# A change to a kernel

A Trainium2 kernel in raw Bass. Each change is traced through the code before it is run; then its result is given, and at the end why.

## The inputs

From the reference program:

~~~python
kernel_name = 'mk_xattn_seq_d4_seqx_r4_b0dc74'
~~~

The reference program's inputs, by name, type and shape:

~~~text
x: float32 [4, 512, 512]
ctx_2048: float32 [4, 1024, 512]
mask_BxS2_bf1: bool [4, 1024]
L0_xattn_ln1_w: float32 [512]
L0_xattn_ln1_b: float32 [512]
L0_xattn_ln2_w: float32 [512]
L0_xattn_ln2_b: float32 [512]
L0_xattn_maa_x: float32 [512]
L0_xattn_maa_w1: float32 [512, 160]
L0_xattn_maa_w2: float32 [5, 32, 512]
L0_xattn_maa_stack: float32 [5, 512]
L0_xattn_time_decay: float32 [512]
L0_xattn_decay_w1: float32 [512, 64]
L0_xattn_decay_w2: float32 [64, 512]
L0_xattn_faaaa: float32 [32, 16]
L0_xattn_Wr: float32 [512, 512]
L0_xattn_Wk: float32 [512, 512]
L0_xattn_Wv: float32 [512, 512]
L0_xattn_Wg: float32 [512, 512]
L0_xattn_Wo: float32 [512, 512]
L0_xattn_gn_w: float32 [512]
L0_xattn_gn_b: float32 [512]
L0_xattn_ffn_maa_k: float32 [512]
L0_xattn_ffn_maa_r: float32 [512]
L0_xattn_ffn_Wk: float32 [512, 512]
L0_xattn_ffn_Wr: float32 [512, 512]
L0_xattn_ffn_Wv: float32 [512, 512]
L1_xattn_ln1_w: float32 [512]
L1_xattn_ln1_b: float32 [512]
L1_xattn_ln2_w: float32 [512]
L1_xattn_ln2_b: float32 [512]
L1_xattn_maa_x: float32 [512]
L1_xattn_maa_w1: float32 [512, 160]
L1_xattn_maa_w2: float32 [5, 32, 512]
L1_xattn_maa_stack: float32 [1, 5, 512]
L1_xattn_time_decay: float32 [512]
L1_xattn_td_w1: float32 [512, 64]
L1_xattn_td_w2: float32 [64, 512]
L1_xattn_u: float32 [32, 16, 1]
L1_xattn_Wr: float32 [512, 512]
L1_xattn_Wk: float32 [512, 512]
L1_xattn_Wv: float32 [512, 512]
L1_xattn_Wg: float32 [512, 512]
L1_xattn_Wo: float32 [512, 512]
L1_xattn_gn_w: float32 [512]
L1_xattn_gn_b: float32 [512]
L1_xattn_ffn_maa_k: float32 [512]
L1_xattn_ffn_maa_r: float32 [512]
L1_xattn_Wfk: float32 [512, 512]
L1_xattn_Wfr: float32 [512, 512]
L1_xattn_Wfv: float32 [512, 512]
L2_xattn_ln1_w: float32 [512]
L2_xattn_ln1_b: float32 [512]
L2_xattn_ln2_w: float32 [512]
L2_xattn_ln2_b: float32 [512]
L2_xattn_maa_x: float32 [512]
L2_xattn_maa_w1: float32 [512, 160]
L2_xattn_maa_w2: float32 [5, 32, 512]
L2_xattn_maa_stack: float32 [1, 5, 512]
L2_xattn_time_decay: float32 [512]
L2_xattn_td_w1: float32 [512, 64]
L2_xattn_td_w2: float32 [64, 512]
L2_xattn_u: float32 [32, 16, 1]
L2_xattn_Wr: float32 [512, 512]
L2_xattn_Wk: float32 [512, 512]
L2_xattn_Wv: float32 [512, 512]
L2_xattn_Wg: float32 [512, 512]
L2_xattn_Wo: float32 [512, 512]
L2_xattn_gn_w: float32 [512]
L2_xattn_gn_b: float32 [512]
L2_xattn_ffn_maa_k: float32 [512]
L2_xattn_ffn_maa_r: float32 [512]
L2_xattn_Wfk: float32 [512, 512]
L2_xattn_Wfr: float32 [512, 512]
L2_xattn_Wfv: float32 [512, 512]
L3_xattn_Wq: float32 [512, 512]
L3_xattn_Wk: float32 [512, 512]
L3_xattn_Wv: float32 [512, 512]
L3_xattn_Wo: float32 [512, 512]
L3_xattn_ln_gamma: float32 [512]
L3_xattn_ln_beta: float32 [512]
L3_xattn_gate: float32 [1]
~~~

## The kernel

This version passes the check below. Parts that the changes do not touch are left out, as marked.

~~~python
from contextlib import ExitStack
import numpy as np
import concourse.bass as bass
from concourse import mybir
F32 = mybir.dt.float32
U8 = mybir.dt.uint8
ALU = mybir.AluOpType
ACT = mybir.ActivationFunctionType
AX_X = mybir.AxisListType.X
P = 128
LAYERS = 3
B, T, E, H = 4, 512, 512, 32
S = E // H
KT = E // P
CHUNKS = 2
TC = T // CHUNKS
COLS = B * TC
HALF = COLS // 2
HB = B // 2
DM, DD = 32, 64
STREAMS = 5
EPS = 1e-5
JH = 8
STEPS = S + 1
AH = 16
AD = E // AH
SK = 1024
ST = SK // P
TT = T // P
HPT = P // AD
SCALE = AD ** -0.5
SQ = SK // 4
LN1W, LN1B, MAAX, PARS1 = 0, 4, 8, 12
MAAS, LN2W, LN2B, FMK, FMR, TDEC, UCOL, GNW, GNB, PARS = 0, 20, 24, 28, 32, 36, 52, 68, 84, 100
W1_AT, W2_AT, TD1_AT, TD2_AT, SMALL = 0, 640, 3200, 3712, 4224
SLOT = KT * E
WK, WV, WR, WG, WO, WFR, WFK, WFV = range(8)
NW = 8
NSLOT = 2
SLOT_LOADS = NW // NSLOT
ORDER = ["k", "v", "r", "w", "g"]
FAN = {"k": 0, "w": 1, "v": 2, "r": 3, "g": 4}
M_MIX, M_ACC, M_MEAN1, M_RSTD1, M_WFV, M_CHUNK = 0, 40, (48, 49, 50, 51), (52, 53), 68, 76
M_WO, M_MEAN2, M_RSTD2 = (54, 55, 56, 57, 58, 61, 62, 64), (59, 60, 65, 66), (63, 67)
J_W1, J_PROJ, J_GSUM, J_GVAR, J_VAR1, J_WFK, J_CHUNK = 0, 4, 48, 49, (50, 51), 62, 70
J_VAR2, J_WFR = (52, 55), (53, 54, 56, 57, 58, 59, 60, 61)
RING = 4
GQ = 4
J_AT = {"k": J_PROJ, "v": J_PROJ + 8, "r": J_PROJ + 16, "td": J_PROJ + 24, "w": J_PROJ + 28, "g": J_PROJ + 36}
CONSTS = 5
X_STORED = 16 * (1 + 2 * LAYERS * CHUNKS)
AT_CONSTS = 1
UNITS = KT * TT
A_Q, A_VAR, A_K, A_T, A_PER = (0, 1, 3, 4), 2, 5, 13, 13 + HPT * UNITS
D_MEAN, D_RSTD, D_V, D_UNIT, D_WO, D_PER = 0, 2, 4, 12, 12 + (HPT + 1) * UNITS, 16 + (HPT + 1) * UNITS
A_HEAD = HPT * UNITS
class Count:
    def __init__(self, sem, per, credit=0):
        self.sem, self.per, self.credit, self.n = sem, per, credit, 0
    def inc(self, instruction, by=1):
        self.n += by
        instruction.then_inc(self.sem, by)
    def at(self, turn, n):
        return turn * self.per + (n + self.credit)
    def close(self):
        assert self.n == self.per, (self.sem, self.n, self.per)
def build(nc, a):
    ctx = ExitStack()
    with ctx:
        mem = ctx.enter_context(nc.sbuf_tensor("mem", [P, 47416], F32))
        psum = ctx.enter_context(nc.psum_tensor("psum", [P, 8, 512], F32))
        def sb(name, shape, dt=F32):
            return ctx.enter_context(nc.sbuf_tensor(name, shape, dt))
        def sem(name):
            return ctx.enter_context(nc.semaphore(name))
        def view(at, pattern=None, size=None, **dims):
            v = mem[:, at:at + size]
            return v.rearrange(pattern, **dims) if pattern else v
        x = view(0, "p (k b t) -> p k b t", 4096, k=KT, b=B)
        hm = {s: view(4096 + 4096 * n, "p (i t) -> p i t", 4096, i=S) for n, s in enumerate("krwvg")}
# ... lines 81 to 84 left out
        th_b = view(4096 * 5 + COLS, None, COLS)
        tdh = view(4096 * 5 + 2 * COLS, None, COLS)
        xl = view(4096 * 3, "p (k b t) -> p k b t", 4096, k=KT, b=B)
        xl_sq = view(4096 * 5, "p (k b t) -> p k b t", 4096, k=KT, b=B)
        A = 4096 * 6
        xa = view(A, "p (k b t) -> p k b t", KT * B * (TC + 1), k=KT, b=B)
        sx = view(A + 4112, "p (k b t) -> p k b t", 4096, k=KT, b=B)
        mix = [view(A + at, "p (k b t) -> p k b t", 4096, k=KT, b=B) for at in (12336, 8224)]
        ROW = JH * (TC + 1)
# ... lines 94 to 103 left out
        att = hm["v"]
# ... lines 105 to 109 left out
        R = A + 18744
# ... lines 111 to 123 left out
        w1 = small[:, W1_AT:W1_AT + 640].rearrange("p (k f) -> p k f", k=KT)
# ... lines 125 to 127 left out
        def par(at, n=0):
            return pars[:, at + n:at + n + 1]
        def par1(at, n=0):
            return pars1[:, at + n:at + n + 1]
        def bank_m(n):
            return psum[:, n % RING, :]
        def bank_j(n):
            return psum[:, RING + n % RING, :]
# ... lines 136 to 146 left out
        m_full = Count(sem("m_full"), M_CHUNK, M_CHUNK)
        m_free = Count(sem("m_free"), M_CHUNK, RING)
        j_full = Count(sem("j_full"), J_CHUNK, J_CHUNK)
        j_free = Count(sem("j_free"), J_CHUNK, RING)
# ... lines 151 to 187 left out
            def __init__(self, turn, m, j, halves, channels, tiles, halves0, channels0, src, diff, squares):
                self.turn, self.src, self.diff, self.squares = turn, src, diff, squares
                self.m_full, self.m_free = m
                self.j_full, self.j_free = j
                self.sq, self.rstd = halves
                self.xn, self.xa, self.sx = channels
                self.mean, self.spread, self.var = tiles
                self.halves0, self.channels0 = halves0, channels0
            def half_at(self, n):
                return self.halves0 + n + 1
            def channel_at(self, n, k):
                return self.channels0 + KT * n + k + 1
            def xn_at(self, n, k):
                return self.halves0 * (KT - 1) + (KT - 1) * n + k + 1
        def norm1(it):
            return Norm(it, (m_full, m_free), (j_full, j_free), (sq_ready, rstd_ready), (xn_ready, xa_ready, sx_ready), (M_MEAN1, M_RSTD1, J_VAR1),
                        0, 2 * KT, xl, xl, xl_sq)
        def norm2(it):
            return Norm(it, (m_full, m_free), (j_full, j_free), (sq_ready, rstd_ready), (xn_ready, xa_ready, sx_ready), (M_MEAN2, M_RSTD2, J_VAR2),
                        2, 0, x, mix[0], mix[1])
        def norm_first():
            return Norm(0, (first_m_full, first_m_free), (first_j_full, first_j_free), (first_sq, first_rstd), (first_xn, first_xa, first_sx),
                        ((0, 1, 2, 3), (4, 5), (0, 1)), 0, 0, xl, xl, xl_sq)
# ... lines 211 to 253 left out
        def bank_a(n):
            return psum[:, 4 + n % 2, :]
        def bank_d(n):
            return psum[:, 6 + n % 2, :]
        def banks_s(n):
            return psum[:, 2 * (n % 2):2 * (n % 2) + 2, :]
        def d_head(u, h):
            return D_UNIT + (HPT + 1) * u + h
        def half(t, n):
            return t[:, :, HB * n:HB * n + HB, :]
        def half2(t, n):
            return half(t, n).rearrange("p k b t -> p k (b t)")
        def over(t, n):
            return t.rearrange("p (o c) -> p o c", o=1).broadcast_to((P, n, t.shape[1]))
        def kv_free(engine, it, step):
            if step >= 4:
                jh, n = (step - 4) // STEPS, (step - 4) % STEPS
                if n == S:
                    engine.wait_ge(m_full.sem, m_full.at(it, M_ACC + RING * jh + RING))
                else:
                    engine.wait_ge(acc_done.sem, acc_done.at(it, jh * S + n + 1))
# ... lines 275 to 280 left out
            def x_half(to, chunk, n):
                return to[chunk].rearrange("p (k b t) -> p k b t", k=KT, b=B)[:, :, HB * n:HB * n + HB, :]
# ... lines 283 to 289 left out
            def load_context(b):
                sp.dma_start(an.rearrange("p k s -> p (k s)"), a["ctx"][bass.ds(b, 1), :, :].rearrange("o p n -> (o p) n")).then_inc(cx_loaded, 16)
            def load_mask(b):
                sp.dma_start(mask_u, a["mask"][bass.ds(b, 1), :].broadcast_to((P, SK))).then_inc(mask_loaded, 16)
# ... lines 294 to 297 left out
                    def load_weight(n):
                        tiles, end = used_by[n - NSLOT] if n >= NSLOT else used_by[n - NSLOT + NW]
                        sp.wait_ge(tiles.sem, tiles.at(it, end if n >= NSLOT else end - tiles.per))
                        src = a["big"][layer, n] if last else a["big"][bass.ds(layer, 1), n, :, :].rearrange("o p n -> (o p) n")
                        sp.dma_start(ring[n % NSLOT], src).then_inc(slot_loaded[n % NSLOT], 16)
# ... lines 303 to 346 left out
            def load_x(to, b, loaded):
                for c in range(CHUNKS):
                    sp.dma_start(to[:, :, c * TC:(c + 1) * TC],
                                 a["xs"][c].rearrange("p (k b t) -> p k b t", k=KT, b=B)[:, :, bass.ds(b, 1), :].rearrange("p k o t -> p k (o t)")).then_inc(loaded, 16)
# ... lines 351 to 353 left out
            def batch_traffic(b, last):
                after = None if last else sp.snap(b + 1)
                sp.wait_ge(out_stored, b * 16 + 16)
                load_x(ay, b, ay_loaded)
                if not last:
                    sp.wait_ge(d_free.sem, d_free.at(b, D_V + ST))
                    load_context(after)
                    load_mask(after)
                    load_x(xq, after, xq_loaded)
                sp.wait_ge(d_free.sem, d_free.at(b, D_PER))
                sp.dma_start(a["out"][bass.ds(b, 1), :, :].rearrange("o p n -> (o p) n"), ay.rearrange("p k t -> p (k t)")).then_inc(out_stored, 16)
# ... lines 365 to 369 left out
        def _(pe):
# ... lines 371 to 374 left out
            def norm_tile(norm, n):
                pe.wait_ge(norm.m_free.sem, norm.m_free.at(norm.turn, n + 1 - RING))
                return bank_m(n)
            def means(norm, n):
                for b in range(HB * n, HB * n + HB):
                    t = norm_tile(norm, norm.mean[b])
                    for k in range(KT):
                        last = mm(t[:, 0:TC], ones[:], norm.src[:, k, b, :], start=k == 0, stop=k == KT - 1)
                    norm.m_full.inc(last)
            def variances(norm, n):
                pe.wait_ge(norm.sq.sem, norm.sq.at(norm.turn, norm.half_at(n)))
                pe.wait_ge(norm.j_free.sem, norm.j_free.at(norm.turn, norm.var[n] + 1 - RING))
                t = bank_j(norm.var[n])
                for k in range(KT):
                    for q in range(P // H):
                        last = mm(t[H * q:H * q + H, 0:TC], ones[:, 0:H], norm.squares[:, k, HB * n + q % HB, :], start=k == 0, stop=k == KT - 1, skip_group_check=True)
                norm.j_full.inc(last)
            def spread(norm, n):
                pe.wait_ge(norm.rstd.sem, norm.rstd.at(norm.turn, norm.half_at(n)))
                t = norm_tile(norm, norm.spread[n])
                for o in range(HB):
                    last = mm(t[:, o * TC:(o + 1) * TC], pick[:, o, :], std[n], start=True, stop=True, skip_group_check=True)
                norm.m_full.inc(last)
# ... lines 398 to 405 left out
            with pe.Fori(0, LAYERS) as layer:
                with pe.Fori(0, CHUNKS) as chunk:
                    it = pe.snap(layer * CHUNKS + chunk)
                    def tile_m(n):
                        pe.wait_ge(m_free.sem, m_free.at(it, n + 1 - RING))
                        return bank_m(n)
                    def tile_j(n):
                        pe.wait_ge(j_free.sem, j_free.at(it, n + 1 - RING))
                        return bank_j(n)
                    def weight(n):
                        pe.wait_ge(slot_loaded[n % NSLOT], it * (16 * SLOT_LOADS) + 16 * (n // NSLOT + 1))
                        return ring[n % NSLOT]
                    pe.wait_ge(small_loaded, layer * 16 + 16)
                    for n in range(2):
                        pe.wait_ge(lmix_ready.sem, lmix_ready.at(it, n + 1))
                        for part in range(2):
                            t = tile_j(J_W1 + 2 * n + part)
                            for k in range(KT):
                                last = mm(t, w1[:, k, DM * part:DM * part + P], half2(mix[1], n)[:, k, :], start=k == 0, stop=k == KT - 1)
                            j_full.inc(last)
                    def second_factor(q, n, k):
                        f = FAN[ORDER[q]]
                        if q == 0 and k == 0:
                            pe.wait_ge(j_free.sem, j_free.at(it, J_W1 + 2 * n + 2))
                        t = tile_m(M_MIX + 8 * q + 4 * n + k)
                        cols = slice(n * HALF, (n + 1) * HALF)
                        m_full.inc(mm(t, w2[:, f, P * k:P * k + P], (th_a if f < 4 else th_b)[:, cols], start=True, stop=True))
                    for n in range(2):
                        for k in range(KT):
                            second_factor(0, n, k)
                    def project(q, s, pair):
                        t = tile_j(J_AT[s] + pair)
                        for o in range(2):
                            i, cols = 2 * pair + o, slice(o * TC, (o + 1) * TC)
                            if s == "w":
                                for b in range(B):
                                    last = mm(t[H * b:H * b + H, cols], td2[:, i, :], tdh[:, b * TC:(b + 1) * TC], start=True, stop=True)
                            else:
                                for k in range(KT):
                                    for b in range(B):
                                        last = mm(t[H * b:H * b + H, cols], w[:, k, i, :], mix[q % 2][:, k, b, :], start=k == 0, stop=k == KT - 1,
                                                  skip_group_check=True)
                        j_full.inc(last)
                    for q, s in enumerate(ORDER):
# ... lines 450 to 456 left out
                        else:
                            w = weight({"k": WK, "v": WV, "r": WR, "g": WG}[s]).rearrange("p (k i h) -> p k i h", k=KT, i=S)
                        for pair in range(S // 2 if s != "g" else 0):
                            second_factor(q + 1, pair // KT, pair % KT)
                            if s == "w" and pair == 0:
                                pe.wait_ge(j_free.sem, j_free.at(it, J_AT["td"] + 4))
                            project(q, s, pair)
                    def position_sums(jh):
                        for j in range(JH * jh, JH * jh + JH):
                            if j % 2 == 0:
                                pe.wait_ge(m_free.sem, m_free.at(it, M_ACC + j // 2 + 1))
                            last = mm(bank_j(J_GSUM)[:, 0:TC], ident[:], att[:, j, :], start=j == 0, stop=j == S - 1, skip_group_check=True)
                        if jh == 1:
                            j_full.inc(last)
                    for jh in range(2):
                        tile_m(M_ACC + RING * jh + RING - 1)
                        for n in range(STEPS):
                            step = jh * STEPS + n
                            if step % 4 == 0 and step // 4 < S // 2:
                                project(STREAMS - 1, "g", step // 4)
                            if step == 2 * STEPS - 4:
                                tile_j(J_GSUM)
                                position_sums(0)
# ... lines 480 to 483 left out
                                    m_full.inc(last)
                            if n < STEPS - 1:
                                acc_done.inc(last)
                    position_sums(1)
                    norm = norm1(it)
                    pe.wait_ge(xl_loaded[0], it * 16 + 32)
                    means(norm, 0)
                    t = tile_j(J_GVAR)
                    for n in range(GQ):
                        pe.wait_ge(gn_act.sem, gn_act.at(it, n + 1))
                        for j in range(S // GQ * n, S // GQ * (n + 1)):
                            last = mm(t[:, 0:TC], ident[:], gsq[:, j, :], start=j == 0, stop=j == S - 1)
                    j_full.inc(last)
                    pe.wait_ge(xl_loaded[1], it * 16 + 32)
                    means(norm, 1)
                    for n in range(2):
                        variances(norm, n)
                    for n in range(2):
                        spread(norm, n)
                    wo_l = weight(WO).rearrange("p (k e) -> p k e", k=KT)
                    def output(n):
                        c, m = n // KT, n % KT
                        if m == 0:
                            pe.wait_ge(og_loaded[c], it * (16 * HB) + 16 * HB)
                        t = tile_m(M_WO[n])
                        for k in range(KT):
                            last = mm(t, wo_l[:, k, P * m:P * m + P], half2(ogc, c)[:, k, :], start=k == 0, stop=k == KT - 1)
                        m_full.inc(last)
                    norm = norm2(it)
                    for n in range(KT + 1):
                        output(n)
                    pe.wait_ge(m_free.sem, m_free.at(it, M_WO[KT - 1] + 1))
                    means(norm, 0)
                    output(KT + 1)
# ... lines 518 to 520 left out
                    output(KT + 3)
                    pe.wait_ge(m_free.sem, m_free.at(it, M_WO[2 * KT - 1] + 1))
                    means(norm, 1)
                    wr, wk = weight(WFR), weight(WFK)
                    for n, (w, tiles) in enumerate(((wr, J_WFR), (wk, range(J_WFK, J_WFK + 8)))):
                        w = w.rearrange("p (k e) -> p k e", k=KT)
                        for c in range(2):
                            pe.wait_ge(fmix_ready.sem, fmix_ready.at(it, 2 * n + c + 1))
                            for m in range(KT):
                                if n == 0 and c == 0 and m == 2:
                                    variances(norm, 1)
                                t = tile_j(tiles[KT * c + m])
                                for k in range(KT):
                                    last = mm(t, w[:, k, P * m:P * m + P], half2(mix[n], c)[:, k, :], start=k == 0, stop=k == KT - 1)
                                j_full.inc(last)
                            if n == 0 and c == 0:
                                spread(norm, 1)
                    w = weight(WFV).rearrange("p (k e) -> p k e", k=KT)
                    for c in range(2):
                        pe.wait_ge(kk_ready.sem, kk_ready.at(it, KT * c + KT))
# ... lines 541 to 551 left out
                def tile_d(n):
                    pe.wait_ge(d_free.sem, d_free.at(b, n + 1 - 2))
                    return bank_d(n)
                def tile_a(n):
                    pe.wait_ge(a_free.sem, a_free.at(b, n + 1 - 2))
                    return bank_a(n)
# ... lines 558 to 595 left out
                def scores(u, h):
                    e, q = u // TT, u % TT
                    pe.wait_ge(s_free.sem, s_free.at(b, HPT * u + h + 1 - 2))
                    t = banks_s(HPT * u + h)
                    for sh in range(2):
                        last = mm(t[:, sh, :], qz[:, HPT * e + h, P * q:P * q + P], keys[:, e, sh * 512:sh * 512 + 512], start=True, stop=True)
                    s_full.inc(last)
                def transposed(u, h):
                    if h == 0:
                        pe.wait_ge(diag_ready.sem, diag_ready.at(b, u + 1))
                    for n, (t, full) in enumerate(((tile_a(A_T + HPT * u + h), a_full), (None, d_full))):
                        if n == 1:
                            t = tile_d(d_head(u, h))
                        for o in range(4):
                            st = 4 * n + o
                            last = mm(t[:, P * o:P * o + P], probs[u % 2][:, h, P * st:P * st + P], diag[:, h, :], start=True, stop=True, skip_group_check=True)
                        full.inc(last)
                def weighted(u):
                    pe.wait_ge(a_free.sem, a_free.at(b, A_T + HPT * u + HPT))
                    t = tile_d(d_head(u, HPT))
                    pe.wait_ge(d_free.sem, d_free.at(b, d_head(u, HPT)))
                    e = u // TT
                    for st in range(ST):
                        for h in range(HPT):
                            last = mm(t[AD * h:AD * h + AD, 0:P], vals[:, st, (HPT * e + h) * AD:(HPT * e + h + 1) * AD], probs_t[:, st, h, :],
                                      start=st == 0, stop=st == ST - 1, skip_group_check=True)
                    d_full.inc(last)
# ... lines 623 to 640 left out
        def _(act):
# ... lines 642 to 648 left out
            def squares(norm, n):
                act.wait_ge(norm.m_free.sem, norm.m_free.at(norm.turn, norm.mean[HB * n + HB - 1] + 1))
                norm.sq.inc(f(half2(norm.squares, n), half2(norm.diff, n), ACT.Square))
            def deviations(norm, n):
                act.wait_ge(norm.j_full.sem, norm.j_full.at(norm.turn, norm.var[n] + 1))
                norm.j_free.inc(f(std[n], bank_j(norm.var[n])[:, 0:TC], ACT.Sqrt, bias=eps[:]))
            def edge(which, slot):
                return edges[:, which, bass.ds(slot, 1), :].rearrange("p s (k b o) -> p (s k) b o", k=KT, o=1)
            def affine(norm, n, scale, bias):
                for k in range(KT):
                    if k < KT - 1:
                        act.wait_ge(norm.xn.sem, norm.xn.at(norm.turn, norm.xn_at(n, k)))
                    else:
                        act.wait_ge(norm.m_free.sem, norm.m_free.at(norm.turn, norm.spread[n] + 1))
                    norm.xa.inc(f(xa[:, k, HB * n:HB * n + HB, 1:TC + 1], norm.diff[:, k, HB * n:HB * n + HB, :], ACT.Identity, scale=scale(k), bias=bias(k)))
            def keep_edge(norm, which):
                act.wait_ge(norm.xa.sem, norm.xa.at(norm.turn, norm.channel_at(1, KT - 1)))
                return f(edge(which, 1), xa[:, :, :, TC:TC + 1], ACT.Copy)
# ... lines 667 to 676 left out
            with act.Fori(0, LAYERS) as layer:
                act.wait_ge(pars_loaded, layer * 16 + 16)
                f(s_now[:], s_first[:], ACT.Copy).then_inc(layer_set, 1)
                act.wait_ge(layer_set, layer + 1)
                with act.Fori(0, CHUNKS) as chunk:
                    it = act.snap(layer * CHUNKS + chunk)
                    def full_j(n):
                        act.wait_ge(j_full.sem, j_full.at(it, n + 1))
                        return bank_j(n)
                    slot1 = act.snap(chunk * -1 + 1)
                    it_layer = act.snap(layer + chunk)
                    for n in range(2):
# ... lines 689 to 692 left out
                        j_free.inc(f(th_b[:, cols], t, ACT.Tanh))
                    def decay(pair):
                        act.wait_ge(j_free.sem, j_free.at(it, J_AT["w"] + pair + 1))
                        w_ready.inc(f(hm["w"][:, 2 * pair:2 * pair + 2, :], hm["w"][:, 2 * pair:2 * pair + 2, :], ACT.Exp, scale=-1.0))
                    for s in ORDER[:-1]:
# ... lines 698 to 715 left out
                    def set_scan(n):
                        jh, i = n // S, n % S
                        if n == 0:
                            act.wait_ge(s_saved.sem, s_saved.at(it, 0))
                            act.wait_ge(w_ready.sem, w_ready.at(it, 8))
                            act.wait_ge(mix_ready.sem, mix_ready.at(it, 2 * STREAMS))
                            act.wait_ge(ruk_step.sem, ruk_step.at(it, 7))
                        kv_free(act, it, jh * STEPS + i)
                        f(kv[(jh * STEPS + i) % 4][:, :, 0:1], s_at[:, i, JH * jh:JH * jh + JH].rearrange("p (j o) -> p j o", o=1), ACT.Copy)
                        if n >= 2:
                            act.wait_ge(scan_ready.sem, scan_ready.at(it, n - 1))
                        scan_set.inc(f(wt[n % 2][:, :, 1:TC + 1], over(hm["w"][:, i, :], JH), ACT.Copy))
                    set_scan(0)
                    set_scan(1)
                    for n in range(2 * S):
                        jh, i = n // S, n % S
                        act.wait_ge(scan_ready.sem, scan_ready.at(it, n + 1))
                        s_saved.inc(f(s_at[:, i, JH * jh:JH * jh + JH].rearrange("p (j o) -> p j o", o=1), s_ext[:, :, TC:TC + 1], ACT.Copy))
                        if n + 2 < 2 * S:
                            set_scan(n + 2)
                        if n % 4 == 0:
                            t = full_j(J_AT["g"] + n // 4).rearrange("p (i t) -> p i t", i=2)
                            j_free.inc(f(hm["g"][:, n // 2:n // 2 + 2, :], t, ACT.Silu))
                    t = full_j(J_GSUM)
                    j_free.inc(f(gsum, t[:, 0:TC], ACT.Copy, scale=-1.0 / S))
                    for n in range(GQ):
                        j = slice(S // GQ * n, S // GQ * (n + 1))
                        act.wait_ge(gn_step.sem, gn_step.at(it, n + 1))
                        gn_act.inc(f(gsq[:, j, :], gd[:, j, :], ACT.Square))
                    t = full_j(J_GVAR)
                    j_free.inc(f(gstd, t[:, 0:TC], ACT.Sqrt, scale=1.0 / S, bias=eps[:]))
                    for n in range(GQ):
                        act.wait_ge(gn_step.sem, gn_step.at(it, GQ + 1 + n + 1))
                        for j in range(S // GQ * n, S // GQ * (n + 1)):
                            last = f(gd[:, j, :], gd[:, j, :], ACT.Identity, scale=par(GNW, j), bias=par(GNB, j))
                        gn_act.inc(last)
                    norm = norm1(it)
                    for n in range(2):
                        squares(norm, n)
                    for n in range(2):
                        deviations(norm, n)
                    norm = norm2(it)
# ... lines 758 to 763 left out
                    def feed(tiles, n, buf, fn):
                        c, m = n // KT, n % KT
                        t = full_j(tiles[n])
                        j_free.inc(f(buf[:, m, c * HALF:(c + 1) * HALF], t, fn))
                    for n in range(2 * KT):
                        if n == 2:
                            deviations(norm, 1)
                        if n == KT:
                            affine(norm, 1, lambda k: par(LN2W, k), lambda k: par(LN2B, k))
                            edge_kept.inc(keep_edge(norm, 0))
                        feed(J_WFR, n, rr, ACT.Sigmoid)
# ... lines 775 to 792 left out
                def full_a(n):
                    act.wait_ge(a_full.sem, a_full.at(b, n + 1))
                    return bank_a(n)
                def square(sh):
                    cols = slice(sh * 512, sh * 512 + 512)
                    act.wait_ge(d_free.sem, d_free.at(b, D_MEAN + sh + 1))
                    asq_ready.inc(f(asq[:, :, cols], an[:, :, cols], ACT.Square))
# ... lines 800 to 833 left out
        def _(dve):
            tt = nc.vector.tensor_tensor
            stt = nc.vector.scalar_tensor_tensor
            nc.vector.memset(ones[:], 1.0 / E).then_inc(const_ready, 1)
            nc.vector.memset(eps[:], EPS).then_inc(const_ready, 1)
            dve.wait_ge(const_ready, 4)
            nc.vector.tensor_copy(pick[:], ident[:].rearrange("p (b h) -> p b h", b=B)[:, :, 0:1].broadcast_to((P, B, P))).then_inc(const_ready, 1)
            dve.sem_inc(m_free.sem, m_free.credit)
            dve.sem_inc(first_m_free.sem, first_m_free.credit)
            def centre(norm, n):
                for b in range(HB * n, HB * n + HB):
                    dve.wait_ge(norm.m_full.sem, norm.m_full.at(norm.turn, norm.mean[b] + 1))
                    norm.m_free.inc(tt(norm.diff[:, :, b, :], norm.src[:, :, b, :], over(bank_m(norm.mean[b])[:, 0:TC], KT), ALU.subtract))
            def invert(norm, n):
                dve.wait_ge(norm.j_free.sem, norm.j_free.at(norm.turn, norm.var[n] + 1))
                norm.rstd.inc(nc.vector.reciprocal(std[n], std[n]))
            def scale(norm, n):
                dve.wait_ge(norm.m_full.sem, norm.m_full.at(norm.turn, norm.spread[n] + 1))
                for k in range(KT):
                    last = tt(half2(norm.diff, n)[:, k, :], half2(norm.diff, n)[:, k, :], bank_m(norm.spread[n]), ALU.mult)
                    (norm.xn if k < KT - 1 else norm.m_free).inc(last)
            def normalise(norm):
                for n in range(2):
                    centre(norm, n)
                for n in range(2):
                    invert(norm, n)
                for n in range(2):
                    scale(norm, n)
            def shift(norm, n):
                for k in range(KT):
                    dve.wait_ge(norm.xa.sem, norm.xa.at(norm.turn, norm.channel_at(n, k)))
                    h = xa[:, k, HB * n:HB * n + HB, :]
                    norm.sx.inc(tt(half(sx, n)[:, k], h[:, :, 0:TC], h[:, :, 1:TC + 1], ALU.subtract))
            def shifted_mix(norm, to, n, factor):
                for k in range(KT):
                    dve.wait_ge(norm.sx.sem, norm.sx.at(norm.turn, norm.channel_at(n, k)))
                    last = stt(half(to, n)[:, k], half(sx, n)[:, k], factor(k), half(xa, n)[:, k, :, 1:TC + 1], ALU.mult, ALU.add)
                return last
# ... lines 872 to 875 left out
            for n in range(2):
                shifted_mix(norm, mix[1], n, lambda k: par1(MAAX, k)).then_inc(lmix_ready.sem, 1)
            with dve.Fori(0, LAYERS) as layer:
                with dve.Fori(0, CHUNKS) as chunk:
                    it = dve.snap(layer * CHUNKS + chunk)
                    def full_m(n):
                        dve.wait_ge(m_full.sem, m_full.at(it, n + 1))
                        return bank_m(n)
                    dve.wait_ge(pars_loaded, layer * 16 + 16)
                    for q, s in enumerate(ORDER):
                        if q >= 2:
                            dve.wait_ge(j_full.sem, j_full.at(it, j_end[ORDER[q - 2]]))
                        if s == "g":
                            dve.wait_ge(j_free.sem, j_free.at(it, J_AT["r"] + 8))
                            for ih in range(2):
                                for i in range(JH):
# ... lines 892 to 898 left out
                        for n in range(2):
                            for k in range(KT):
                                t = full_m(M_MIX + 8 * q + 4 * n + k)
                                m_free.inc(stt(half2(mix[q % 2], n)[:, k, :], t, par(MAAS, KT * FAN[s] + k), half2(sx, n)[:, k, :], ALU.add, ALU.mult))
                            dve.wait_ge(m_free.sem, m_free.at(it, M_MIX + 8 * q + 4 * n + 4))
                            mix_ready.inc(tt(half(mix[q % 2], n), half(mix[q % 2], n), half(xa, n)[:, :, :, 1:TC + 1], ALU.add))
                    dve.wait_ge(j_full.sem, j_full.at(it, J_AT["td"] + 4))
                    ruk_step.inc(nc.vector.memset(wt[0][:, :, 0:1], 0.0))
                    dve.wait_ge(ruk_step.sem, ruk_step.at(it, 7))
                    def collect(jh):
                        for c in range(RING):
                            t = full_m(M_ACC + RING * jh + c)
                            m_free.inc(nc.vector.tensor_copy(att[:, JH * jh + 2 * c:JH * jh + 2 * c + 2, :].rearrange("p j t -> p (j t)"), t))
                    for n in range(2 * S):
                        jh, i = n // S, n % S
                        step = jh * STEPS + i
# ... lines 915 to 922 left out
                        if i == S - 1:
                            kv_free(dve, it, step + 1)
                            rs_ready.inc(tt(kv[(step + 1) % 4][:, :, 0:TC], hm["v"][:, JH * jh:JH * jh + JH, :], over(ruk, JH), ALU.mult))
                        if n == S + 1:
                            collect(0)
                    collect(1)
                    dve.wait_ge(s_saved.sem, s_saved.at(it, 2 * S))
                    dve.wait_ge(j_free.sem, j_free.at(it, J_GSUM + 1))
                    for n in range(GQ):
                        j = slice(S // GQ * n, S // GQ * (n + 1))
                        gn_step.inc(tt(gd[:, j, :], att[:, j, :], over(gsum, S // GQ), ALU.add))
                    dve.wait_ge(j_free.sem, j_free.at(it, J_GVAR + 1))
                    gn_step.inc(nc.vector.reciprocal(gstd, gstd))
                    dve.wait_ge(gn_step.sem, gn_step.at(it, GQ + 1))
                    for n in range(GQ):
# ... lines 938 to 940 left out
                        dve.wait_ge(gn_act.sem, gn_act.at(it, GQ + n + 1))
                        j = slice(S // GQ * n, S // GQ * (n + 1))
                        og_ready.inc(tt(att[:, j, :], gd[:, j, :], hm["g"][:, j, :], ALU.mult))
                    normalise(norm1(it))
                    norm = norm2(it)
                    def residual(n):
                        c, m = n // KT, n % KT
                        if m == 0:
                            dve.wait_ge(x_loaded[c], it * 16 + 16)
                        t = full_m(M_WO[n])
                        m_free.inc(tt(half2(x, c)[:, m, :], half2(x, c)[:, m, :], t, ALU.add))
                    def feed_mix(to, at, n):
                        fmix_ready.inc(shifted_mix(norm, to, n, lambda k: par(at, k)))
                    for n in range(KT + 1):
                        residual(n)
                    dve.wait_ge(m_free.sem, m_free.at(it, M_WO[KT - 1] + 1))
                    centre(norm, 0)
                    residual(KT + 1)
                    invert(norm, 0)
                    residual(KT + 2)
                    scale(norm, 0)
                    residual(KT + 3)
                    dve.wait_ge(m_free.sem, m_free.at(it, M_WO[2 * KT - 1] + 1))
                    centre(norm, 1)
                    shift(norm, 0)
                    feed_mix(mix[0], FMR, 0)
                    invert(norm, 1)
                    scale(norm, 1)
                    shift(norm, 1)
                    feed_mix(mix[0], FMR, 1)
                    dve.wait_ge(j_full.sem, j_full.at(it, J_VAR2[1] + 1))
                    feed_mix(mix[1], FMK, 0)
                    feed_mix(mix[1], FMK, 1)
                    norm = norm1(it)
                    for n in range(2):
                        shift(norm, n)
                    dve.wait_ge(j_full.sem, j_full.at(it, J_WFK + 8))
                    for n in range(2):
                        lmix_ready.inc(shifted_mix(norm, mix[1], n, lambda k: par1(MAAX, k)))
                    for c in range(2):
# ... lines 981 to 984 left out
                        for m in range(KT):
                            dve.wait_ge(m_free.sem, m_free.at(it, M_WFV + KT * c + m + 1))
                            last = tt(half2(x_new, c)[:, m, :], half2(x, c)[:, m, :], rr[:, m, c * HALF:(c + 1) * HALF], ALU.add)
                        x_done.inc(last)
# ... lines 989 to 993 left out
                def full_d(n):
                    dve.wait_ge(d_full.sem, d_full.at(b, n + 1))
                    return bank_d(n)
# ... lines 997 to 1069 left out
def kernel(**inputs):
    import concourse.bacc as bacc
    from concourse.bass_utils import run_bass_kernel_spmd
    def arr(name):
        return np.asarray(inputs[name])
    def cols(v):
        return np.reshape(v, (KT, P)).T
    def per_head(v):
        return np.tile(np.reshape(v, (H, S)), (B, 1))
    def channel_major(wt):
        n = wt.shape[1]
        return wt.reshape(KT, P, n).transpose(1, 0, 2).reshape(P, KT * n)
    def by_position(wt):
        return wt.reshape(wt.shape[0], H, S).transpose(0, 2, 1).reshape(wt.shape[0], E)
# ... lines 1084 to 1086 left out
        def p(key):
            return arr(f"L{n}_xattn_{name.get(key, key)}")
# ... lines 1089 to 1105 left out
    arrays = {
# ... lines 1107 to 1117 left out
        "gate": np.tile(arr("L3_xattn_gate").reshape(1, 1), (P, 1)),
# ... lines 1119 to 1121 left out
    aps = {k: nc.dram_tensor(f"{k}_dram", v.shape, mybir.dt.from_np(v.dtype), kind="ExternalInput").ap() for k, v in arrays.items()}
    aps["og"] = nc.dram_tensor("og_dram", (B * H, S, TC), F32).ap()
    aps["xs"] = nc.dram_tensor("xs_dram", (CHUNKS, P, KT * COLS), F32).ap()
    aps["out"] = nc.dram_tensor("out_dram", (B, P, KT * T), F32, kind="ExternalOutput").ap()
# ... lines 1126 to 1130 left out
~~~

## The check

Each version is built for the chip and then run in the instruction-level simulator with its race detector on. The run must end, and the outputs must be finite and agree with the reference within bounds. A version can fail by a data race, a semaphore race, a deadlock, NaN or inf, wrong values, a read of memory that it has not written, or a refusal by the build. The simulator fills memory that was never written with NaN and refuses most reads of bytes that still belong to an earlier tile.

## Change 1, to the kernel above

~~~diff
--- before.py
+++ after.py
@@ -40,10 +40,13 @@
 SLOT_LOADS = NW // NSLOT
 ORDER = ["k", "v", "r", "w", "g"]
 FAN = {"k": 0, "w": 1, "v": 2, "r": 3, "g": 4}
-M_MIX, M_ACC, M_MEAN1, M_RSTD1, M_WFV, M_CHUNK = 0, 40, (48, 49, 50, 51), (52, 53), 68, 76
-M_WO, M_MEAN2, M_RSTD2 = (54, 55, 56, 57, 58, 61, 62, 64), (59, 60, 65, 66), (63, 67)
+M_MIX, M_ACC, M_MEAN1, M_RSTD1, M_WFV, M_CHUNK = 0, 40, (48, 49, 50, 51), (55, 57), 68, 76
+M_WO, M_MEAN2, M_RSTD2 = (52, 53, 54, 56, 58, 61, 62, 64), (59, 60, 65, 66), (63, 67)
 J_W1, J_PROJ, J_GSUM, J_GVAR, J_VAR1, J_WFK, J_CHUNK = 0, 4, 48, 49, (50, 51), 62, 70
-J_VAR2, J_WFR = (52, 55), (53, 54, 56, 57, 58, 59, 60, 61)
+J_VAR2, J_WFR = (52, 54), (53, 55, 56, 57, 58, 59, 60, 61)
+MIX_AHEAD = 12
+G_STEPS = (0, 0, 0, 4, 8, 12, 16, 20)
+G_OUT = (0, 1, 2, 4, 8, 12, 15, 19)
 RING = 4
 GQ = 4
 J_AT = {"k": J_PROJ, "v": J_PROJ + 8, "r": J_PROJ + 16, "td": J_PROJ + 24, "w": J_PROJ + 28, "g": J_PROJ + 36}
@@ -416,13 +419,12 @@
                         pe.wait_ge(slot_loaded[n % NSLOT], it * (16 * SLOT_LOADS) + 16 * (n // NSLOT + 1))
                         return ring[n % NSLOT]
                     pe.wait_ge(small_loaded, layer * 16 + 16)
-                    for n in range(2):
+                    def first_factor(n, part):
                         pe.wait_ge(lmix_ready.sem, lmix_ready.at(it, n + 1))
-                        for part in range(2):
-                            t = tile_j(J_W1 + 2 * n + part)
-                            for k in range(KT):
-                                last = mm(t, w1[:, k, DM * part:DM * part + P], half2(mix[1], n)[:, k, :], start=k == 0, stop=k == KT - 1)
-                            j_full.inc(last)
+                        t = tile_j(J_W1 + 2 * n + part)
+                        for k in range(KT):
+                            last = mm(t, w1[:, k, DM * part:DM * part + P], half2(mix[1], n)[:, k, :], start=k == 0, stop=k == KT - 1)
+                        j_full.inc(last)
                     def second_factor(q, n, k):
                         f = FAN[ORDER[q]]
                         if q == 0 and k == 0:
@@ -430,9 +432,15 @@
                         t = tile_m(M_MIX + 8 * q + 4 * n + k)
                         cols = slice(n * HALF, (n + 1) * HALF)
                         m_full.inc(mm(t, w2[:, f, P * k:P * k + P], (th_a if f < 4 else th_b)[:, cols], start=True, stop=True))
-                    for n in range(2):
-                        for k in range(KT):
-                            second_factor(0, n, k)
+                    def second_factors(first, end):
+                        for n in range(first, end):
+                            second_factor(n // 8, n % 8 // KT, n % KT)
+                    first_factor(0, 0)
+                    first_factor(0, 1)
+                    first_factor(1, 0)
+                    second_factors(0, KT)
+                    first_factor(1, 1)
+                    second_factors(KT, MIX_AHEAD)
                     def project(q, s, pair):
                         t = tile_j(J_AT[s] + pair)
                         for o in range(2):
@@ -457,10 +465,11 @@
                         else:
                             w = weight({"k": WK, "v": WV, "r": WR, "g": WG}[s]).rearrange("p (k i h) -> p k i h", k=KT, i=S)
                         for pair in range(S // 2 if s != "g" else 0):
-                            second_factor(q + 1, pair // KT, pair % KT)
                             if s == "w" and pair == 0:
                                 pe.wait_ge(j_free.sem, j_free.at(it, J_AT["td"] + 4))
                             project(q, s, pair)
+                            ahead = MIX_AHEAD + 8 * q + pair
+                            second_factors(ahead, min(ahead + 1, 8 * STREAMS))
                     def position_sums(jh):
                         for j in range(JH * jh, JH * jh + JH):
                             if j % 2 == 0:
@@ -472,8 +481,9 @@
                         tile_m(M_ACC + RING * jh + RING - 1)
                         for n in range(STEPS):
                             step = jh * STEPS + n
-                            if step % 4 == 0 and step // 4 < S // 2:
-                                project(STREAMS - 1, "g", step // 4)
+                            for pair in range(S // 2):
+                                if G_STEPS[pair] == step:
+                                    project(STREAMS - 1, "g", pair)
                             if step == 2 * STEPS - 4:
                                 tile_j(J_GSUM)
                                 position_sums(0)
@@ -484,10 +494,10 @@
                                     m_full.inc(last)
                             if n < STEPS - 1:
                                 acc_done.inc(last)
-                    position_sums(1)
                     norm = norm1(it)
                     pe.wait_ge(xl_loaded[0], it * 16 + 32)
                     means(norm, 0)
+                    position_sums(1)
                     t = tile_j(J_GVAR)
                     for n in range(GQ):
                         pe.wait_ge(gn_act.sem, gn_act.at(it, n + 1))
@@ -496,10 +506,6 @@
                     j_full.inc(last)
                     pe.wait_ge(xl_loaded[1], it * 16 + 32)
                     means(norm, 1)
-                    for n in range(2):
-                        variances(norm, n)
-                    for n in range(2):
-                        spread(norm, n)
                     wo_l = weight(WO).rearrange("p (k e) -> p k e", k=KT)
                     def output(n):
                         c, m = n // KT, n % KT
@@ -509,9 +515,16 @@
                         for k in range(KT):
                             last = mm(t, wo_l[:, k, P * m:P * m + P], half2(ogc, c)[:, k, :], start=k == 0, stop=k == KT - 1)
                         m_full.inc(last)
+                    output(0)
+                    variances(norm, 0)
+                    output(1)
+                    variances(norm, 1)
+                    output(2)
+                    spread(norm, 0)
+                    output(3)
+                    spread(norm, 1)
+                    output(4)
                     norm = norm2(it)
-                    for n in range(KT + 1):
-                        output(n)
                     pe.wait_ge(m_free.sem, m_free.at(it, M_WO[KT - 1] + 1))
                     means(norm, 0)
                     output(KT + 1)
@@ -527,14 +540,14 @@
                         for c in range(2):
                             pe.wait_ge(fmix_ready.sem, fmix_ready.at(it, 2 * n + c + 1))
                             for m in range(KT):
+                                if n == 0 and c == 0 and m == 1:
+                                    variances(norm, 1)
                                 if n == 0 and c == 0 and m == 2:
-                                    variances(norm, 1)
+                                    spread(norm, 1)
                                 t = tile_j(tiles[KT * c + m])
                                 for k in range(KT):
                                     last = mm(t, w[:, k, P * m:P * m + P], half2(mix[n], c)[:, k, :], start=k == 0, stop=k == KT - 1)
                                 j_full.inc(last)
-                            if n == 0 and c == 0:
-                                spread(norm, 1)
                     w = weight(WFV).rearrange("p (k e) -> p k e", k=KT)
                     for c in range(2):
                         pe.wait_ge(kk_ready.sem, kk_ready.at(it, KT * c + KT))
@@ -725,6 +738,10 @@
                         if n >= 2:
                             act.wait_ge(scan_ready.sem, scan_ready.at(it, n - 1))
                         scan_set.inc(f(wt[n % 2][:, :, 1:TC + 1], over(hm["w"][:, i, :], JH), ACT.Copy))
+                    def collect(jh):
+                        for c in range(RING):
+                            act.wait_ge(m_full.sem, m_full.at(it, M_ACC + RING * jh + c + 1))
+                            m_free.inc(f(att[:, JH * jh + 2 * c:JH * jh + 2 * c + 2, :].rearrange("p j t -> p (j t)"), bank_m(M_ACC + RING * jh + c), ACT.Copy))
                     set_scan(0)
                     set_scan(1)
                     for n in range(2 * S):
@@ -733,15 +750,20 @@
                         s_saved.inc(f(s_at[:, i, JH * jh:JH * jh + JH].rearrange("p (j o) -> p j o", o=1), s_ext[:, :, TC:TC + 1], ACT.Copy))
                         if n + 2 < 2 * S:
                             set_scan(n + 2)
-                        if n % 4 == 0:
-                            t = full_j(J_AT["g"] + n // 4).rearrange("p (i t) -> p i t", i=2)
-                            j_free.inc(f(hm["g"][:, n // 2:n // 2 + 2, :], t, ACT.Silu))
+                        if n in G_OUT:
+                            pair = G_OUT.index(n)
+                            t = full_j(J_AT["g"] + pair).rearrange("p (i t) -> p i t", i=2)
+                            j_free.inc(f(hm["g"][:, 2 * pair:2 * pair + 2, :], t, ACT.Silu))
+                        if n == S + 1:
+                            collect(0)
+                    collect(1)
                     t = full_j(J_GSUM)
                     j_free.inc(f(gsum, t[:, 0:TC], ACT.Copy, scale=-1.0 / S))
                     for n in range(GQ):
                         j = slice(S // GQ * n, S // GQ * (n + 1))
                         act.wait_ge(gn_step.sem, gn_step.at(it, n + 1))
                         gn_act.inc(f(gsq[:, j, :], gd[:, j, :], ACT.Square))
+                    squares(norm1(it), 0)
                     t = full_j(J_GVAR)
                     j_free.inc(f(gstd, t[:, 0:TC], ACT.Sqrt, scale=1.0 / S, bias=eps[:]))
                     for n in range(GQ):
@@ -750,8 +772,7 @@
                             last = f(gd[:, j, :], gd[:, j, :], ACT.Identity, scale=par(GNW, j), bias=par(GNB, j))
                         gn_act.inc(last)
                     norm = norm1(it)
-                    for n in range(2):
-                        squares(norm, n)
+                    squares(norm, 1)
                     for n in range(2):
                         deviations(norm, n)
                     norm = norm2(it)
@@ -766,9 +787,9 @@
                         t = full_j(tiles[n])
                         j_free.inc(f(buf[:, m, c * HALF:(c + 1) * HALF], t, fn))
                     for n in range(2 * KT):
+                        if n == 1:
+                            deviations(norm, 1)
                         if n == 2:
-                            deviations(norm, 1)
-                        if n == KT:
                             affine(norm, 1, lambda k: par(LN2W, k), lambda k: par(LN2B, k))
                             edge_kept.inc(keep_edge(norm, 0))
                         feed(J_WFR, n, rr, ACT.Sigmoid)
@@ -905,10 +926,6 @@
                     dve.wait_ge(j_full.sem, j_full.at(it, J_AT["td"] + 4))
                     ruk_step.inc(nc.vector.memset(wt[0][:, :, 0:1], 0.0))
                     dve.wait_ge(ruk_step.sem, ruk_step.at(it, 7))
-                    def collect(jh):
-                        for c in range(RING):
-                            t = full_m(M_ACC + RING * jh + c)
-                            m_free.inc(nc.vector.tensor_copy(att[:, JH * jh + 2 * c:JH * jh + 2 * c + 2, :].rearrange("p j t -> p (j t)"), t))
                     for n in range(2 * S):
                         jh, i = n // S, n % S
                         step = jh * STEPS + i
@@ -923,14 +940,13 @@
                         if i == S - 1:
                             kv_free(dve, it, step + 1)
                             rs_ready.inc(tt(kv[(step + 1) % 4][:, :, 0:TC], hm["v"][:, JH * jh:JH * jh + JH, :], over(ruk, JH), ALU.mult))
-                        if n == S + 1:
-                            collect(0)
-                    collect(1)
                     dve.wait_ge(s_saved.sem, s_saved.at(it, 2 * S))
                     dve.wait_ge(j_free.sem, j_free.at(it, J_GSUM + 1))
                     for n in range(GQ):
                         j = slice(S // GQ * n, S // GQ * (n + 1))
                         gn_step.inc(tt(gd[:, j, :], att[:, j, :], over(gsum, S // GQ), ALU.add))
+                    norm = norm1(it)
+                    centre(norm, 0)
                     dve.wait_ge(j_free.sem, j_free.at(it, J_GVAR + 1))
                     gn_step.inc(nc.vector.reciprocal(gstd, gstd))
                     dve.wait_ge(gn_step.sem, gn_step.at(it, GQ + 1))
@@ -941,8 +957,7 @@
                         dve.wait_ge(gn_act.sem, gn_act.at(it, GQ + n + 1))
                         j = slice(S // GQ * n, S // GQ * (n + 1))
                         og_ready.inc(tt(att[:, j, :], gd[:, j, :], hm["g"][:, j, :], ALU.mult))
-                    normalise(norm1(it))
-                    norm = norm2(it)
+                    centre(norm, 1)
                     def residual(n):
                         c, m = n // KT, n % KT
                         if m == 0:
@@ -951,8 +966,16 @@
                         m_free.inc(tt(half2(x, c)[:, m, :], half2(x, c)[:, m, :], t, ALU.add))
                     def feed_mix(to, at, n):
                         fmix_ready.inc(shifted_mix(norm, to, n, lambda k: par(at, k)))
-                    for n in range(KT + 1):
-                        residual(n)
+                    residual(0)
+                    invert(norm, 0)
+                    residual(1)
+                    invert(norm, 1)
+                    residual(2)
+                    scale(norm, 0)
+                    residual(3)
+                    scale(norm, 1)
+                    residual(4)
+                    norm = norm2(it)
                     dve.wait_ge(m_free.sem, m_free.at(it, M_WO[KT - 1] + 1))
                     centre(norm, 0)
                     residual(KT + 1)
@@ -960,10 +983,10 @@
                     residual(KT + 2)
                     scale(norm, 0)
                     residual(KT + 3)
+                    shift(norm, 0)
+                    feed_mix(mix[0], FMR, 0)
                     dve.wait_ge(m_free.sem, m_free.at(it, M_WO[2 * KT - 1] + 1))
                     centre(norm, 1)
-                    shift(norm, 0)
-                    feed_mix(mix[0], FMR, 0)
                     invert(norm, 1)
                     scale(norm, 1)
                     shift(norm, 1)
~~~

### Trace

1. Hunks, in order.
- Constants: M_RSTD1 to (55, 57), M_WO to (52, 53, 54, 56, 58, ...), J_VAR2 to (52, 54), J_WFR to (53, 55, ...); new MIX_AHEAD, G_STEPS, G_OUT.
- PE: first_factor split and interleaved; second_factors run 12 tiles ahead; project before its second_factor.
- PE: g projections at G_STEPS; means(norm1, 0) before position_sums(1); variances and spread of norm1 between outputs; norm2's variances(1) and spread(1) earlier.
- ACT: collect moves here from DVE (att, m_free); Silu at G_OUT; squares(norm1, 0) before the GVAR evacuation; deviations(1) and affine(1) earlier.
- DVE: centre(norm1, 0) before GVAR, centre(norm1, 1) after the gating; residuals interleaved; shift and feed_mix of half 0 before centre(norm2, 1).

2. Do the M numbers match issue order on PE? means 48, 49, then 50, 51; output(0) 52, output(1) 53, output(2) 54, spread(0) 55, output(3) 56, spread(1) 57, output(4) 58, norm2 means 59, 60, output(5) at 61. DVE frees 48, 49, 50, 51, residuals 52, 53, 54, scale 55, residual 56, scale 57, residual 58. The two lists agree. On J: 50, 51, then 52, WFR[0] 53, variances(1) 54 at m == 1, WFR[1] 55. ACT runs feed(0) 53, deviations(1) 54, feed(1) 55, so these agree too.

3. Is every second factor issued once? Up front: 0..11. In the loop `ahead = 12 + 8*q + pair`: q=0 gives 12..19, q=1 20..27, q=2 28..35, q=3 36..39 and then empty by `min(..., 40)`. Total 40. Could running ahead lock? Tile 19 waits m_free 16, tiles of q=1, which DVE frees without needing a projection. Tile 20 waits m_free 17, a q=2 tile; DVE's wait `j_end[ORDER[0]]` is met since project(0) is fully issued. Tile 28 waits 25 after project(1) in the same way. Tile 36 waits 33 after project(2), and DVE at "g" also needs j_free of r. No cycle shows in the printed waits.

4. Does DVE overwrite mix[1] (q=1) while first_factor(1, 1) still reads it? The first q=1 stt waits m_full 9, an increment of a matmul issued after first_factor(1, 1). The Trainium skill states that matmuls complete in program order, so the read is over. th_a and th_b of half 1 are covered by the k == 0 wait, j_free 4.

5. g projections. Pairs 0..2 at step 0 take J 40..42, the last waiting j_free 39, a w tile. Pair 3 at step 4 needs 40. ACT takes pair 6 at n=15; PE issues it at step 16, which lies in jh=0 before `tile_m(47)`. That projection needs only steps 0..15, and ACT has already issued set_scan(17). Pair 7: step 20 is jh=1, n=3, scan index 19, and G_OUT[7]=19. PE's jh=1 starts on m_free 44, which ACT's collect(0) at n=17 supplies; collect(0) needs m_full 44, already reachable from rs_ready. set_scan(20) needs acc_done of jh=1, and comes after collect(0). No lock.

6. Is ACT as second incrementer of m_free a semaphore race? ACT adds 41..48. DVE's next increment is centre(norm1, 0), after `dve.wait_ge(j_free.sem, j_free.at(it, J_GSUM + 1))`, which ACT increments after collect(1). ACT's 41 follows m_full 41, which follows tile_m(43)'s wait on m_free 40. The phases do not mix.
Does collect overwrite hm["v"] too soon (att = hm["v"])? collect(0) follows scan_ready 18, later on DVE than the jh=0 reads. collect(1) follows m_full 45.., raised in the last accumulation step, which also consumes the `rs_ready` product. Its operands, PSUM read and fp32 SBUF write on ScalarE, are legal.

7. squares(norm1, 0) on ACT. It now sits after the four gsq squares and before `full_j(J_GVAR)`. It waits m_free 50, supplied by the moved centre(norm, 0). What does it write? norm1 passes xl_sq as squares: `xl_sq = view(4096 * 5, ..., 4096)`, floats 20480..24575. Who else owns them? `hm = {s: view(4096 + 4096 * n, ...) for n, s in enumerate("krwvg")}`: g is n=4, start 4096 + 16384 = 20480. So xl_sq and hm["g"] are the same bytes.

8. Is hm["g"] dead by then? Its last reader is DVE's `og_ready.inc(tt(att[:, j, :], gd[:, j, :], hm["g"][:, j, :], ALU.mult))`. That waits `gn_act.at(it, GQ + n + 1)`, values 5..8, which ACT raises only in the Identity loop, after squares(norm1, 0) and the GVAR Sqrt. In the old text both squares came after the gating, since their m_free increments came from normalise, behind all og products. Now every og product is later than the overwrite.

9. Which elements? Half 0 is b = 0, 1 for each k: offsets 1024k .. 1024k + 511. hm["g"] row j lies at 256j, so rows j = 0, 1, 4, 5, 8, 9, 12, 13 hold squared deviations of xl in place of silu(g). Half of the gated output is multiplied by the wrong factor, on each layer and chunk. The figures are finite, so no NaN follows.

10. Could this be met as a race instead? The Silu writes and squares are both on ACT, with j_free GSUM, DVE centre and m_free 50 between them. The DVE read waits a gn_act value raised by a later ACT instruction, and the queue of ScalarE is strict FIFO. So write then read is ordered; the data is simply wrong. PE's later variances reads xl_sq intact, because DVE only reads hm["g"].

11. Could centre(norm, 0) or the earlier means harm or lock? means waits `xl_loaded[0]`; what SP waits for before that load is left out (layer_traffic). xl is hm["w"] space, dead after the scan, and the load's target is untouched by the diff. If SP waited on something past GSUM a lock would arise; no printed line shows that.

12. Remaining places. norm1 tail: output(0) waits og_loaded; variances(0) needs sq 1; ACT deviations(0) follows squares(1), needing m_free 52 from centre(norm, 1); no cycle. norm2: feed_mix(mix[0], FMR, 0) writes mix[0] half 0 after affine(0) has read it, by way of xa and sx; centre(norm2, 1) then writes half 1 only. ACT's affine(1) needs scale(1), which needs spread(1) at m == 2, after the tile that feed(1) wants is issued. Closed.

13. Weighing: the tile numbering, the look-ahead and the collect move hold. The overwrite of hm["g"] by xl_sq half 0 is certain on every schedule and ordered by semaphores, so the forecast is finite wrong output. The unseen load wait of step 11 and a race report are the lesser alternatives.

Verdict before the run: it gives wrong values (chance of passing: 4 in 100).

### Result

The version produced NaN or inf.

~~~text
NonfiniteError: dt.float32@psum_set:[[4096, 128], [1, 1024]]_acted has 1 nonfinite elements, 0.000762939453125%
~~~

## Trying a fix

Steps 7 to 9 found the fault, but step 9's finite forecast was wrong: one nonfinite value in a [128, 1024] activated PSUM tile is likely an exponential overflowing on corrupted scores. squares(norm1, 0) must wait until every hm["g"] product is over, so m_free 51 rather than 50.

~~~diff
--- before.py
+++ after.py
@@ -764,5 +764,4 @@
                         act.wait_ge(gn_step.sem, gn_step.at(it, n + 1))
                         gn_act.inc(f(gsq[:, j, :], gd[:, j, :], ACT.Square))
-                    squares(norm1(it), 0)
                     t = full_j(J_GVAR)
                     j_free.inc(f(gstd, t[:, 0:TC], ACT.Sqrt, scale=1.0 / S, bias=eps[:]))
@@ -773,4 +772,6 @@
                         gn_act.inc(last)
                     norm = norm1(it)
+                    act.wait_ge(m_free.sem, m_free.at(it, norm.mean[HB] + 1))
+                    squares(norm, 0)
                     squares(norm, 1)
                     for n in range(2):
~~~

DVE raises m_free 51 in centre(norm, 1), behind all four og products, so both halves of xl_sq are written after hm["g"] is dead. The Identity loop precedes the new wait on ACT, so no cycle forms, and sq still counts half 0 first. The remaining risk is a second fault in left-out lines or another cause of the overflow; both look small. Chance of passing: 85 in 100.

The patched version passed the check.

The pass confirms that the early squares were the fault and that no second one trips this check; the patched version was not run on a chip. It cures the fault, giving up squares(norm1, 0) beside the group-norm tail. "must wait" holds while `xl_sq` shares the bytes of `hm["g"]`; another place for `xl_sq` could also do, if dead by then, which left-out lines decide. The overflow's place stays likely.

## Why change 1 failed

Bytes may be written again only after the last reader of what they hold, and `xl_sq` and `hm["g"]` are two views of the same bytes of `mem`. Before the change the `m_free` counts for which ACT waited came from `normalise`, behind every gating product. A chip would meet the fault too: ACT's strict FIFO, which the Trainium skill's page on PSUM states, and the `gn_act` waits fix the same wrong order. Whether a value overflows there was not run.

The trace in hindsight. Steps 7 and 8 reached the cause. Step 9 went wrong: "The figures are finite, so no NaN follows." It looked only at the product by the wrong gate and assumed that nothing later could overflow. Step 13 carried this into "finite wrong output".

The printed code gave a warning. The product goes through `wo_l` into the residual `x` over three layers and two chunks, and the cross-attention then forms `scores` in `banks_s` and `probs`. A squared deviation of `xl` can be far larger than the gate value that it replaces, and an exponential can turn a merely large score into inf. Whether that happens depends on magnitudes and on softmax lines that are left out, so the printed lines did not settle finite wrong values against NaN or inf; the trace should have left NaN or inf open.

Step 11 left a lock open on the unseen xl load. The patched version keeps the same early `means(norm, 0)` and runs to its end, so no such lock exists in it.

To carry over. When a write is moved earlier, compare its view's float range with every alias and find the last reader of each. If garbage then enters a residual stream that feeds a softmax, keep overflow among the outcomes.
